# Prologue reordering, PE warm-up and early activation-table load, output path moved one frame earlier, and a PE-transposed tail for the last two slots

A Trainium2 kernel in raw Bass, reviewed for correctness before it was run.

## The reference

~~~python
import numpy as np
import jax
import jax.numpy as jnp
def _softmax(x, axis=-1):
    return jax.nn.softmax(x, axis=axis)
def _gelu(x):
    return jax.nn.gelu(x, approximate=True)
def _silu(x):
    return jax.nn.silu(x)
def _sigmoid(x):
    return jax.nn.sigmoid(x)
def _layernorm(x, axis=-1, eps=1e-05):
    m = jnp.mean(x, axis=axis, keepdims=True)
    v = jnp.var(x, axis=axis, keepdims=True)
    return (x - m) / jnp.sqrt(v + eps)
def _scatter_add(tgt, idx, src, axis=0):
    return tgt.at[idx].add(src)
def _segment_sum(src, seg, n):
    return jax.ops.segment_sum(src, seg, n)
kernel_name = 'mk_adj_resnorm_d1_adj_r2_10e70f'
def setup_inputs(seed: int=0):
    np.random.seed(seed)
    _w = jnp.asarray
    def _rec_inputs():
        import jax
        import jax.numpy as jnp
        _gk = jax.random.key(seed)
        x = 7.22e-05 + 1 * jax.random.normal(jax.random.fold_in(_gk, 1), (64, 128, 256), jnp.float32)
        _a = jax.random.bernoulli(jax.random.fold_in(_gk, 2), 0.125, (128, 128))
        _a = jnp.logical_or(_a, jnp.swapaxes(_a, -1, -2))
        _a = jnp.logical_or(_a, jnp.eye(128, dtype=bool))
        _af = _a.astype(jnp.float32)
        _af = _af * jax.random.uniform(jax.random.fold_in(_gk, 3), (128, 128), jnp.float32, 0.05, 0.00390622)
        adj = _af
        return (x, adj)
    x, adj = _rec_inputs()
    def _L0_gnn_setup():
        import jax, jax.numpy as jnp
        import numpy as np
        B, N, D, T = (64, 128, 256, 3)
        def _lin(v, W, b):
            return jnp.einsum('...i,oi->...o', v, W) + b
        key = jax.random.key(seed)
        ks = jax.random.split(key, 12)
        s2 = 1.0 / np.sqrt(2 * D)
        s1 = 1.0 / np.sqrt(D)
        return {'x': jax.random.normal(ks[0], (B, N, D), jnp.float32), 'in_mat': jax.random.uniform(ks[1], (N, N), jnp.float32) / N, 'out_mat': jax.random.uniform(ks[2], (N, N), jnp.float32) / N, 'w3_w': jax.random.normal(ks[3], (D, 2 * D), jnp.float32) * s2, 'w3_b': jnp.zeros((D,), jnp.float32), 'u3_w': jax.random.normal(ks[4], (D, D), jnp.float32) * s1, 'u3_b': jnp.zeros((D,), jnp.float32), 'w4_w': jax.random.normal(ks[5], (D, 2 * D), jnp.float32) * s2, 'w4_b': jnp.zeros((D,), jnp.float32), 'w5_w': jax.random.normal(ks[6], (D, 2 * D), jnp.float32) * s2, 'w5_b': jnp.zeros((D,), jnp.float32), 'u5_w': jax.random.normal(ks[7], (D, D), jnp.float32) * s1, 'u5_b': jnp.zeros((D,), jnp.float32)}
    _L0_gnn_all = _L0_gnn_setup()
    _L0_gnn_in = {k: v for k, v in _L0_gnn_all.items() if k in ('w3_w', 'w3_b', 'u3_w', 'u3_b', 'w4_w', 'w4_b', 'w5_w', 'w5_b', 'u5_w', 'u5_b')}
    del _L0_gnn_all
    return {'x': x, 'adj': adj, 'L0_gnn_w3_w': _L0_gnn_in['w3_w'], 'L0_gnn_w3_b': _L0_gnn_in['w3_b'], 'L0_gnn_u3_w': _L0_gnn_in['u3_w'], 'L0_gnn_u3_b': _L0_gnn_in['u3_b'], 'L0_gnn_w4_w': _L0_gnn_in['w4_w'], 'L0_gnn_w4_b': _L0_gnn_in['w4_b'], 'L0_gnn_w5_w': _L0_gnn_in['w5_w'], 'L0_gnn_w5_b': _L0_gnn_in['w5_b'], 'L0_gnn_u5_w': _L0_gnn_in['u5_w'], 'L0_gnn_u5_b': _L0_gnn_in['u5_b']}
def reference(x, adj, L0_gnn_w3_w, L0_gnn_w3_b, L0_gnn_u3_w, L0_gnn_u3_b, L0_gnn_w4_w, L0_gnn_w4_b, L0_gnn_w5_w, L0_gnn_w5_b, L0_gnn_u5_w, L0_gnn_u5_b):
    import jax
    import jax.numpy as jnp
    def _L0_gnn_ref(x, in_mat, out_mat, w3_w, w3_b, u3_w, u3_b, w4_w, w4_b, w5_w, w5_b, u5_w, u5_b):
        import jax, jax.numpy as jnp
        import numpy as np
        B, N, D, T = (64, 128, 256, 3)
        def _lin(v, W, b):
            return jnp.einsum('...i,oi->...o', v, W) + b
        h = x
        for _ in range(T):
            a_in = jnp.einsum('nm,bmd->bnd', in_mat, h)
            a_out = jnp.einsum('nm,bmd->bnd', out_mat, h)
            av = jnp.concatenate([a_in, a_out], axis=-1)
            z = jax.nn.sigmoid(_lin(av, w3_w, w3_b) + _lin(h, u3_w, u3_b))
            r = jax.nn.sigmoid(_lin(av, w4_w, w4_b) + _lin(h, u3_w, u3_b))
            hv = jnp.tanh(_lin(av, w5_w, w5_b) + _lin(r * h, u5_w, u5_b))
            h = (1.0 - z) * h + z * hv
        return h
    x = _layernorm(x + _L0_gnn_ref(x, adj, adj, L0_gnn_w3_w, L0_gnn_w3_b, L0_gnn_u3_w, L0_gnn_u3_b, L0_gnn_w4_w, L0_gnn_w4_b, L0_gnn_w5_w, L0_gnn_w5_b, L0_gnn_u5_w, L0_gnn_u5_b), axis=-1)
    return x
_drawn_inputs = setup_inputs
def setup_inputs(seed=0):
    import zlib
    import numpy as np
    out = dict(_drawn_inputs(seed))
    spreads = {'L0_gnn_w3_b': (0.0, 0.442),
     'L0_gnn_u3_b': (0.0, 0.387),
     'L0_gnn_w4_b': (0.0, 0.8),
     'L0_gnn_w5_b': (0.0, 0.1),
     'L0_gnn_u5_b': (0.0, 0.1)}
    factors = {'L0_gnn_w4_w': 3.296}
    for name, (base, spread) in spreads.items():
        noise = np.random.default_rng([zlib.crc32(name.encode()), seed]).standard_normal(out[name].shape)
        drawn = base * np.exp(spread * noise) if base else spread * noise
        out[name] = jnp.asarray(drawn.astype(out[name].dtype))
    for name, factor in factors.items():
        out[name] = (out[name] * factor).astype(out[name].dtype)
    return out
~~~

## The kernel before

This version passed the check below.

~~~python
from contextlib import ExitStack
import concourse.bass as bass
from concourse import mybir
F32 = mybir.dt.float32
F32R = mybir.dt.float32r
ALU = mybir.AluOpType
ACT = mybir.ActivationFunctionType
STEPS = 3
SLOTS = 4
P = 128
EPS = 1e-5
def build(nc, x, adj, w3_w, w3_b, u3_w, u3_b, w4_w, w4_b, w5_w, w5_b, u5_w, u5_b, out):
    B, N, D = x.shape
    ROWS = 512
    GB = ROWS // N
    C = D // P
    HB = GB // 2
    HALF = ROWS // 2
    FR = STEPS * SLOTS
    ROUNDS = B // (GB * SLOTS)
    BLK = 32
    QUADS = P // BLK
    NBLK = ROWS // BLK
    DMA = 16
    assert N == P and C == 2 and GB == 4 and ROUNDS * GB * SLOTS == B
    x_rows = x.rearrange("b n d -> n b d")
    x_blocks = x.rearrange("b n d -> (b n) d").rearrange("(k r) (c q f) -> q r c k f", r=BLK, c=C, f=BLK)
    out_rows = out.rearrange("b n d -> n b d")
    ctx = ExitStack()
    with ctx:
        def sb(name, shape, dt=F32):
            return ctx.enter_context(nc.sbuf_tensor(name, shape, dt))
        def ps(name):
            return ctx.enter_context(nc.psum_tensor(name, [P, 2, ROWS], F32))
        def sem(name):
            return ctx.enter_context(nc.semaphore(name))
        ident = sb("ident", [P, P])
        neg_half = sb("neg_half", [P, GB])
        wide = [sb(f"wide{k}", [P, C, 2 * D]) for k in range(3)]
        square = [sb(f"square{k}", [P, C, D]) for k in range(2)]
        wsum = [sb(f"wsum{k}", [P, C, D]) for k in range(3)]
        adj_in = sb("adj_in", [P, N])
        bias_rows = sb("bias_rows", [5 * C, P])
        bias_in = sb("bias_in", [P, 5, C])
        bias = sb("bias", [P, 3, C])
        wt_hi = [sb(f"wt_hi{k}", [P, C, D], F32R) for k in range(5)]
        wt_lo = [sb(f"wt_lo{k}", [P, C, D], F32R) for k in range(5)]
        adjT = sb("adjT", [P, N])
        W3, W4, W5, U3, U5 = range(5)
        BZ, BR, BV = range(3)
        xT = [sb(f"xT{q}", [P, C, ROWS]) for q in range(SLOTS)]
        hT = [sb(f"hT{q}", [P, C, ROWS]) for q in range(SLOTS)]
        hn = [sb(f"hn{q}", [P, C, GB, P]) for q in range(SLOTS)]
        stats = [sb(f"stats{q}", [P, GB, 6]) for q in range(SLOTS)]
        meanvar = [sb(f"meanvar{q}", [P, GB, 2]) for q in range(SLOTS)]
        var_eps = [sb(f"var_eps{q}", [P, GB]) for q in range(SLOTS)]
        neg_mean = [sb(f"neg_mean{q}", [P, GB]) for q in range(SLOTS)]
        rstd = [sb(f"rstd{q}", [P, GB]) for q in range(SLOTS)]
        shift = [sb(f"shift{q}", [P, GB]) for q in range(SLOTS)]
        x_in = [sb(f"x_in{k}", [P, GB, D]) for k in range(2)]
        x_blk = [sb(f"x_blk{k}", [P, C, NBLK, BLK]) for k in range(2)]
        hb = [sb(f"hb{k}", [P, C, GB, QUADS, BLK]) for k in range(2)]
        z = [sb(f"z{k}", [P, C, ROWS]) for k in range(2)]
        y = [sb(f"y{k}", [P, GB, D]) for k in range(2)]
        hT_hi = sb("hT_hi", [P, C, ROWS], F32R)
        hT_lo = sb("hT_lo", [P, C, ROWS], F32R)
        aT_hi = sb("aT_hi", [P, C, ROWS], F32R)
        aT_lo = sb("aT_lo", [P, C, ROWS], F32R)
        u_sb = sb("u_sb", [P, C, ROWS])
        rh = sb("rh", [P, C, ROWS])
        rh_hi = sb("rh_hi", [P, C, ROWS], F32R)
        rh_lo = sb("rh_lo", [P, C, ROWS], F32R)
        dz = sb("dz", [P, C, ROWS])
        ps_v, ps_uz, ps_a, ps_r = ps("ps_v"), ps("ps_uz"), ps("ps_a"), ps("ps_r")
        def f32(t):
            return t.bitcast(F32)
        def half(t, h):
            return t[:, :, h * HALF:(h + 1) * HALF]
        def by_chunk(bank):
            return bank.rearrange("p (c r) -> p c r", c=C)
        def by_batch(bank):
            return bank.rearrange("p (b d) -> p b d", b=HB)
        w_loaded = [sem(f"w_loaded{k}") for k in range(5)]
        adj_loaded, bias_loaded = sem("adj_loaded"), sem("bias_loaded")
        ident_zero, ident_ready, neg_half_ready = sem("ident_zero"), sem("ident_ready"), sem("neg_half_ready")
        adjT_ready = sem("adjT_ready")
        wsum_ready, bias_ready = sem("wsum_ready"), sem("bias_ready")
        bias_transposed, bias_copied = sem("bias_transposed"), sem("bias_copied")
        adj_transposed = sem("adj_transposed")
        wt_transposed, wt_hi_ready, wt_lo_ready = sem("wt_transposed"), sem("wt_hi_ready"), sem("wt_lo_ready")
        x_loaded = [sem(f"x_loaded{k}") for k in range(2)]
        blocks_loaded = [sem(f"blocks_loaded{k}") for k in range(2)]
        stored = [sem(f"stored{k}") for k in range(2)]
        xT_ready = [sem(f"xT_ready{q}") for q in range(SLOTS)]
        xh_ready = [sem(f"xh_ready{q}") for q in range(SLOTS)]
        moved = [sem(f"moved{q}") for q in range(SLOTS)]
        stats_ready = [sem(f"stats_ready{q}") for q in range(SLOTS)]
        meanvar_ready = [sem(f"meanvar_ready{q}") for q in range(SLOTS)]
        var_eps_ready = [sem(f"var_eps_ready{q}") for q in range(SLOTS)]
        neg_mean_ready = [sem(f"neg_mean_ready{q}") for q in range(SLOTS)]
        rstd_ready = [sem(f"rstd_ready{q}") for q in range(SLOTS)]
        shift_ready = [sem(f"shift_ready{q}") for q in range(SLOTS)]
        normed = [sem(f"normed{q}") for q in range(SLOTS)]
        hb_ready = sem("hb_ready")
        y_transposed = sem("y_transposed")
        hT_hi_ready = sem("hT_hi_ready")
        hT_lo_ready = sem("hT_lo_ready")
        a_ready = sem("a_ready")
        a_hi_ready = sem("a_hi_ready")
        a_lo_ready = sem("a_lo_ready")
        u_ready = sem("u_ready")
        u_copied = sem("u_copied")
        rpre_ready = sem("rpre_ready")
        rsum_ready = sem("rsum_ready")
        r_ready = sem("r_ready")
        zpre_ready = sem("zpre_ready")
        z_ready = sem("z_ready")
        rh_ready = sem("rh_ready")
        rh_hi_ready = sem("rh_hi_ready")
        rh_lo_ready = sem("rh_lo_ready")
        vpre_ready = sem("vpre_ready")
        v_ready = sem("v_ready")
        d_ready = sem("d_ready")
        zd_ready = sem("zd_ready")
        h_ready = sem("h_ready")
        pool_passed, dve_passed = sem("pool_passed"), sem("dve_passed")
        def frames(i, j):
            return FR * i + (j + 1)
        def moves(i, j):
            return QUADS ** 2 * DMA * (STEPS * i + j // SLOTS + 1)
        def turn(i, q):
            return SLOTS // 2 * i + (q // 2 + 1)
        def frame_before(i, j):
            return (i, j - 1) if j > 0 else (i - 1, FR - 1)
        def h_of(j):
            return xT[j] if j < SLOTS else hT[j % SLOTS]
        PREPARED = (U3, W4, W3, W5, U5)
        wt_bank = {U3: ps_r[:, 0, :], W4: ps_v[:, 0, :], W3: ps_v[:, 1, :], W5: ps_a[:, 0, :], U5: ps_a[:, 1, :]}
        adj_bank = ps_r[:, 1, 0:N]
        bias_bank = ps_r[:, 1, N:N + 5 * C]
        block = ctx.enter_context(nc.Block())
        @block.sync
        def _(sp):
            def load_blocks(i, q):
                for f in range(QUADS):
                    sp.dma_start(x_blk[q % 2][f * BLK:(f + 1) * BLK, :, :, :],
                                 x_blocks[f, :, :, bass.ds((SLOTS * i + q) * NBLK, NBLK), :])\
                      .then_inc(blocks_loaded[q % 2], DMA)
            def load_rows(i, q):
                sp.dma_start(x_in[q % 2][:, :, :],
                             x_rows[:, bass.ds((SLOTS * i + q) * GB, GB), :]).then_inc(x_loaded[q % 2], DMA)
            def load(i, q):
                oi, oq = (i, q - 2) if q >= 2 else (i - 1, q + 2)
                sp.wait_ge(xT_ready[oq], oi + 1)
                load_blocks(i, q)
                sp.wait_ge(a_ready, 2 * frames(oi, oq))
                load_rows(i, q)
            def move(i, j):
                sp.wait_ge(hb_ready, frames(i, j))
                for n in range(QUADS):
                    for f in range(QUADS):
                        sp.dma_start(hn[j % SLOTS][n * BLK:(n + 1) * BLK, :, :, f * BLK:(f + 1) * BLK],
                                     hb[j % 2][f * BLK:(f + 1) * BLK, :, :, n, :]).then_inc(moved[j % SLOTS], DMA)
            def store(i, q):
                sp.wait_ge(normed[q], GB * (i + 1))
                sp.dma_start(out_rows[:, bass.ds((SLOTS * i + q) * GB, GB), :],
                             y[q % 2][:, :, :]).then_inc(stored[q % 2], DMA)
            def frame(i, j, carry):
                if j < 2:
                    load(i, j + 2)
                if carry and 1 <= j <= SLOTS:
                    store(i - 1, j - 1)
                if carry or j > 0:
                    move(*frame_before(i, j))
            for k in range(2):
                sp.sem_inc(stored[k], DMA)
            wide_in = [w3_w, w4_w, w5_w]
            sp.dma_start(adj_in[:, :], adj).then_inc(adj_loaded, DMA)
            load_blocks(0, 0)
            load_rows(0, 0)
            for k in (W4, W3, W5):
                sp.dma_start(wide[k][:, :, :],
                             wide_in[k].rearrange("(c p) i -> p c i", p=P)).then_inc(w_loaded[k], DMA)
            load_blocks(0, 1)
            load_rows(0, 1)
            EARLY = SLOTS + 1
            for j in range(EARLY):
                frame(0, j, False)
            with sp.Fori(1, ROUNDS) as i:
                load(i, 0)
                load(i, 1)
                for j in range(EARLY, FR):
                    frame(i - 1, j, True)
                for j in range(EARLY):
                    frame(i, j, True)
            last = ROUNDS - 1
            for j in range(EARLY, FR):
                frame(last, j, True)
            for q in range(SLOTS - 1):
                store(last, q)
            for hf in range(2):
                part = slice(hf * HB, (hf + 1) * HB)
                sp.wait_ge(normed[SLOTS - 1], GB * last + HB * (hf + 1))
                sp.dma_start(out_rows[:, B - GB + hf * HB:B - GB + (hf + 1) * HB, :],
                             y[1][:, part, :]).then_inc(stored[1], DMA)
            sp.wait_ge(stored[0], DMA * (SLOTS // 2 * ROUNDS + 1))
            sp.wait_ge(stored[1], DMA * (SLOTS // 2 * ROUNDS + 2))
        @block.tensor
        def _(pe):
            def product(dst, lhs_hi, lhs_lo, rhs_hi, rhs_lo, first, last):
                nc.tensor.matmul(dst, lhs_lo, rhs_hi, start=first, stop=False, skip_group_check=True)
                nc.tensor.matmul(dst, lhs_hi, rhs_lo, start=False, stop=False, skip_group_check=True)
                return nc.tensor.matmul(dst, lhs_hi, rhs_hi, start=False, stop=last, skip_group_check=True)
            def dense(dst, k, oc, hi, lo, start, stop):
                for kc in range(C):
                    cols = slice(oc * P, (oc + 1) * P)
                    done = product(dst[:, oc, :], wt_hi[k][:, kc, cols], wt_lo[k][:, kc, cols],
                                   hi[:, kc, :], lo[:, kc, :], start and kc == 0, stop and kc == C - 1)
                return done
            def aggregate(i, j):
                q = j % SLOTS
                if j < SLOTS:
                    pe.wait_ge(x_loaded[q % 2], DMA * turn(i, q))
                else:
                    pe.wait_ge(moved[q], moves(i, j - SLOTS))
                for hf in range(2):
                    bank = by_chunk(ps_a[:, hf, :])
                    for bb in range(HB):
                        b = hf * HB + bb
                        for c in range(C):
                            h_nodes = x_in[q % 2][:, b, c * P:(c + 1) * P] if j < SLOTS else hn[q][:, c, b, :]
                            done = nc.tensor.matmul(bank[:, c, bb * N:(bb + 1) * N], h_nodes,
                                                    adjT[:, :], start=True, stop=True)
                    done.then_inc(a_ready, 1)
            def u_product(i, j):
                pe.wait_ge(hT_hi_ready, C * frames(i, j))
                pe.wait_ge(hT_lo_ready, C * frames(i, j))
                for oc in range(C):
                    dense(ps_uz, U3, oc, hT_hi, hT_lo, True, True).then_inc(u_ready, 1)
            def first_half(i, j):
                aggregate(i, j)
                pe.wait_ge(z_ready, C * frames(*frame_before(i, j)))
                u_product(i, j)
            def gate_r(i, j):
                pe.wait_ge(a_hi_ready, 2 * frames(i, j))
                pe.wait_ge(a_lo_ready, 2 * frames(i, j))
                for oc in range(C):
                    dense(ps_r, W4, oc, aT_hi, aT_lo, True, True).then_inc(rpre_ready, 1)
            def gate_z(i, j):
                for oc in range(C):
                    pe.wait_ge(u_copied, C * frames(i, j) - 1 + oc)
                    dense(ps_uz, W3, oc, aT_hi, aT_lo, False, True).then_inc(zpre_ready, 1)
            def value(i, j, carry):
                for oc in range(C):
                    if carry or j > 0:
                        pe.wait_ge(d_ready, C * frames(*frame_before(i, j)) - 1 + oc)
                    dense(ps_v, W5, oc, aT_hi, aT_lo, True, False)
            def second_half(i, j, carry):
                gate_r(i, j)
                gate_z(i, j)
                value(i, j, carry)
            def candidate(i, j):
                pe.wait_ge(rh_hi_ready, C * frames(i, j))
                pe.wait_ge(rh_lo_ready, C * frames(i, j))
                for oc in range(C):
                    dense(ps_v, U5, oc, rh_hi, rh_lo, False, True).then_inc(vpre_ready, 1)
            def transpose_weight(k):
                if k in (U3, U5):
                    pe.wait_ge(w_loaded[k], DMA)
                    src = square[k - U3]
                else:
                    pe.wait_ge(wsum_ready, (W4, W3, W5).index(k) + 1)
                    src = wsum[k]
                dst = wt_bank[k].rearrange("p (c o) -> p c o", c=C)
                for kc in range(C):
                    for oc in range(C):
                        done = nc.tensor.transpose(dst[:, kc, oc * P:(oc + 1) * P],
                                                   src[:, oc, kc * P:(kc + 1) * P], ident[:, :])
                done.then_inc(wt_transposed, 1)
            def weight_ready(k):
                pe.wait_ge(wt_hi_ready, PREPARED.index(k) + 1)
                pe.wait_ge(wt_lo_ready, PREPARED.index(k) + 1)
            def first_round():
                pe.wait_ge(ident_ready, 1)
                pe.wait_ge(adj_loaded, DMA)
                nc.tensor.transpose(adj_bank, adj_in[:, :], ident[:, :]).then_inc(adj_transposed, 1)
                transpose_weight(U3)
                pe.wait_ge(adjT_ready, 1)
                aggregate(0, 0)
                transpose_weight(W4)
                weight_ready(U3)
                u_product(0, 0)
                pe.wait_ge(bias_loaded, 5 * DMA)
                nc.tensor.transpose(bias_bank, bias_rows[:, :],
                                    ident[0:5 * C, 0:5 * C]).then_inc(bias_transposed, 1)
                transpose_weight(W3)
                weight_ready(W4)
                pe.wait_ge(bias_copied, 1)
                gate_r(0, 0)
                transpose_weight(W5)
                weight_ready(W3)
                gate_z(0, 0)
                transpose_weight(U5)
                weight_ready(W5)
                value(0, 0, False)
                weight_ready(U5)
                first_half(0, 1)
                candidate(0, 0)
                for j in range(1, FR):
                    second_half(0, j, False)
                    if j < FR - 1:
                        first_half(0, j + 1)
                        candidate(0, j)
            first_round()
            with pe.Fori(1, ROUNDS) as i:
                first_half(i, 0)
                candidate(i - 1, FR - 1)
                for j in range(FR):
                    second_half(i, j, True)
                    if j < FR - 1:
                        first_half(i, j + 1)
                        candidate(i, j)
            last, q = ROUNDS - 1, SLOTS - 1
            candidate(last, FR - 1)
            for c in range(C):
                pe.wait_ge(h_ready, C * frames(last, FR - 1) - 1 + c)
                for b in range(GB):
                    done = nc.tensor.transpose(by_batch(ps_r[:, b // HB, :])[:, b % HB, c * P:(c + 1) * P],
                                               hT[q][:, c, b * N:(b + 1) * N], ident[:, :])
                    if c == C - 1 and b % HB == HB - 1:
                        done.then_inc(y_transposed, 1)
        @block.scalar
        def _(act):
            def split_first_half(i, j):
                for hf in range(2):
                    a_high(i, j, hf)
                copy_u(i, j)
            def a_high(i, j, hf):
                act.wait_ge(a_ready, 2 * frames(i, j) - 1 + hf)
                nc.scalar.copy(half(aT_hi, hf), by_chunk(ps_a[:, hf, :])).then_inc(a_hi_ready, 1)
            def h_high(i, j, c):
                if j < SLOTS:
                    act.wait_ge(xT_ready[j], i + 1)
                else:
                    act.wait_ge(h_ready, C * frames(i, j - SLOTS) - 1 + c)
                nc.scalar.copy(hT_hi[:, c, :], h_of(j)[:, c, :]).then_inc(hT_hi_ready, 1)
            def copy_u(i, j):
                for oc in range(C):
                    act.wait_ge(u_ready, C * frames(i, j) - 1 + oc)
                    nc.scalar.copy(u_sb[:, oc, :], ps_uz[:, oc, :]).then_inc(u_copied, 1)
            def tanh_v(i, j):
                for oc in range(C):
                    act.wait_ge(vpre_ready, C * frames(i, j) - 1 + oc)
                    nc.scalar.activation(ps_v[:, oc, :], ps_v[:, oc, :], ACT.Tanh,
                                         bias=bias[:, BV, oc:oc + 1]).then_inc(v_ready, 1)
            def normalise(i, q):
                act.wait_ge(shift_ready[q], i + 1)
                act.wait_ge(stored[q % 2], DMA * turn(i, q))
                for b in range(GB):
                    nc.scalar.activation(y[q % 2][:, b, :].rearrange("p (c f) -> p c f", c=C),
                                         hn[q][:, :, b, :], ACT.Identity, bias=shift[q][:, b:b + 1],
                                         scale=rstd[q][:, b:b + 1]).then_inc(normed[q], 1)
            def frame(i, j, carry, following):
                if carry or j > 0:
                    tanh_v(*frame_before(i, j))
                if carry and j < SLOTS:
                    normalise(i - 1, j)
                for oc in range(C):
                    if following:
                        h_high(*following, oc)
                    act.wait_ge(rsum_ready, C * frames(i, j) - 1 + oc)
                    nc.scalar.activation(ps_r[:, oc, :], ps_r[:, oc, :], ACT.Sigmoid,
                                         bias=bias[:, BR, oc:oc + 1]).then_inc(r_ready, 1)
                for oc in range(C):
                    act.wait_ge(zpre_ready, C * frames(i, j) - 1 + oc)
                    if (carry or j >= 2) and oc == 0:
                        act.wait_ge(zd_ready, C * frames(i, j - 2))
                    nc.scalar.activation(z[j % 2][:, oc, :], ps_uz[:, oc, :], ACT.Sigmoid,
                                         bias=bias[:, BZ, oc:oc + 1]).then_inc(z_ready, 1)
                    act.wait_ge(rh_ready, C * frames(i, j) - 1 + oc)
                    nc.scalar.copy(rh_hi[:, oc, :], rh[:, oc, :]).then_inc(rh_hi_ready, 1)
                if following:
                    split_first_half(*following)
            def weight_high(k):
                act.wait_ge(wt_transposed, PREPARED.index(k) + 1)
                nc.scalar.copy(wt_hi[k][:, :, :], wt_bank[k].rearrange("p (c o) -> p c o", c=C))\
                  .then_inc(wt_hi_ready, 1)
            act.dma_start(square[0][:, :, :], u3_w.rearrange("(c p) i -> p c i", p=P)).then_inc(w_loaded[U3], DMA)
            act.dma_start(square[1][:, :, :], u5_w.rearrange("(c p) i -> p c i", p=P)).then_inc(w_loaded[U5], DMA)
            for n, b in enumerate((w3_b, u3_b, w4_b, w5_b, u5_b)):
                act.dma_start(bias_rows[C * n:C * (n + 1), :], b.rearrange("(c p) -> c p", p=P)).then_inc(bias_loaded, DMA)
            act.wait_ge(adj_transposed, 1)
            nc.scalar.copy(adjT[:, :], adj_bank).then_inc(adjT_ready, 1)
            weight_high(U3)
            for c in range(C):
                h_high(0, 0, c)
            for hf in range(2):
                a_high(0, 0, hf)
            weight_high(W4)
            copy_u(0, 0)
            act.wait_ge(bias_transposed, 1)
            nc.scalar.copy(bias_in[:, :, :], bias_bank.rearrange("p (n c) -> p n c", c=C)).then_inc(bias_copied, 1)
            weight_high(W3)
            weight_high(W5)
            weight_high(U5)
            act.wait_ge(bias_ready, 3)
            for j in range(FR - 1):
                frame(0, j, False, (0, j + 1))
            with act.Fori(1, ROUNDS) as i:
                frame(i - 1, FR - 1, False, (i, 0))
                for j in range(FR - 1):
                    frame(i, j, True, (i, j + 1))
            last = ROUNDS - 1
            frame(last, FR - 1, False, None)
            normalise(last, 0)
            tanh_v(last, FR - 1)
            normalise(last, 1)
            normalise(last, 2)
            q = SLOTS - 1
            act.wait_ge(stored[1], DMA * turn(last, q))
            for hf in range(2):
                act.wait_ge(shift_ready[q], last + 1 + hf)
                for b in range(hf * HB, (hf + 1) * HB):
                    nc.scalar.activation(y[1][:, b, :], by_batch(ps_r[:, hf, :])[:, b % HB, :], ACT.Identity,
                                         bias=shift[q][:, b:b + 1], scale=rstd[q][:, b:b + 1]).then_inc(normed[q], 1)
        @block.vector
        def _(dve):
            def statistics(i, q):
                dve.wait_ge(moved[q], moves(i, FR - SLOTS + q))
                for b in range(GB):
                    nc.vector.bn_stats(stats[q][:, b, :], hn[q][:, :, b, :]).then_inc(stats_ready[q], 1)
                dve.wait_ge(stats_ready[q], GB * (i + 1))
                dve.sem_inc(dve_passed, 1)
                for b in range(GB):
                    nc.vector.bn_aggr(meanvar[q][:, b, :], stats[q][:, b, :]).then_inc(meanvar_ready[q], 1)
            def transpose_x(i, q):
                dve.wait_ge(blocks_loaded[q % 2], QUADS * DMA * turn(i, q))
                nc.vector.transpose(xT[q][:, :, :].rearrange("p c r -> p (c r)"),
                                    x_blk[q % 2][:, :, :, :].rearrange("p c k f -> p (c k f)")).then_inc(xT_ready[q], 1)
            def transpose_blocks(i, j, again):
                dve.wait_ge(h_ready, C * frames(i, j))
                if again:
                    bi, bj = (i, j - 2) if j >= 2 else (i - 1, j - 2 + FR)
                    dve.wait_ge(moved[bj % SLOTS], moves(bi, bj))
                nc.vector.transpose(hb[j % 2][:, :, :, :, :].rearrange("p c b n f -> p (c b n f)"),
                                    hT[j % SLOTS][:, :, :].rearrange("p c r -> p (c r)")).then_inc(hb_ready, 1)
            def a_low(i, j, hf):
                dve.wait_ge(a_hi_ready, 2 * frames(i, j) - 1 + hf)
                nc.vector.tensor_tensor(half(aT_lo, hf), by_chunk(ps_a[:, hf, :]), f32(half(aT_hi, hf)),
                                        ALU.subtract).then_inc(a_lo_ready, 1)
            def v_minus_h(i, j, c):
                dve.wait_ge(v_ready, C * frames(i, j) - 1 + c)
                nc.vector.tensor_tensor(dz[:, c, :], ps_v[:, c, :], h_of(j)[:, c, :],
                                        ALU.subtract).then_inc(d_ready, 1)
            def times_z(i, j, c):
                dve.wait_ge(d_ready, C * frames(i, j) - 1 + c)
                nc.vector.tensor_tensor(dz[:, c, :], dz[:, c, :], z[j % 2][:, c, :],
                                        ALU.mult).then_inc(zd_ready, 1)
            def new_h(i, j, c):
                dve.wait_ge(zd_ready, C * frames(i, j) - 1 + c)
                base = h_of(j)
                if j >= FR - SLOTS:
                    base = xT[j % SLOTS]
                    dve.wait_ge(xh_ready[j % SLOTS], i + 1)
                nc.vector.tensor_tensor(hT[j % SLOTS][:, c, :], dz[:, c, :], base[:, c, :],
                                        ALU.add).then_inc(h_ready, 1)
            def add_u(i, j, c):
                dve.wait_ge(rpre_ready, C * frames(i, j) - 1 + c)
                dve.wait_ge(u_copied, C * frames(i, j) - 1 + c)
                nc.vector.tensor_tensor(ps_r[:, c, :], ps_r[:, c, :], u_sb[:, c, :],
                                        ALU.add).then_inc(rsum_ready, 1)
            def times_r(i, j, c):
                dve.wait_ge(r_ready, C * frames(i, j) - 1 + c)
                nc.vector.tensor_tensor(rh[:, c, :], ps_r[:, c, :], h_of(j)[:, c, :],
                                        ALU.mult).then_inc(rh_ready, 1)
            def rh_low(i, j, c):
                dve.wait_ge(rh_hi_ready, C * frames(i, j) - 1 + c)
                nc.vector.tensor_tensor(rh_lo[:, c, :], rh[:, c, :], f32(rh_hi[:, c, :]),
                                        ALU.subtract).then_inc(rh_lo_ready, 1)
            def h_low(i, j, c):
                dve.wait_ge(hT_hi_ready, C * frames(i, j) - 1 + c)
                nc.vector.tensor_tensor(hT_lo[:, c, :], h_of(j)[:, c, :], f32(hT_hi[:, c, :]),
                                        ALU.subtract).then_inc(hT_lo_ready, 1)
            def frame(i, j, carry, following):
                before = carry or j > 0
                if following and following[1] < SLOTS:
                    transpose_x(*following)
                if before:
                    bi, bj = frame_before(i, j)
                    v_minus_h(bi, bj, 0)
                    times_z(bi, bj, 0)
                    v_minus_h(bi, bj, 1)
                    new_h(bi, bj, 0)
                    times_z(bi, bj, 1)
                add_u(i, j, 0)
                if before:
                    new_h(bi, bj, 1)
                add_u(i, j, 1)
                for c in range(C):
                    if following:
                        h_low(*following, c)
                    times_r(i, j, c)
                rh_low(i, j, 0)
                rh_low(i, j, 1)
                if before:
                    transpose_blocks(bi, bj, carry or bj >= 2)
                if j == FR - 1:
                    statistics(i, 0)
                elif carry and j < SLOTS - 1:
                    statistics(i - 1, j + 1)
                if following:
                    for hf in range(2):
                        a_low(*following, hf)
            def sum_halves(k):
                dve.wait_ge(w_loaded[k], DMA)
                nc.vector.tensor_tensor(wsum[k][:, :, :], wide[k][:, :, 0:D], wide[k][:, :, D:2 * D],
                                        ALU.add).then_inc(wsum_ready, 1)
            def weight_low(k):
                dve.wait_ge(wt_hi_ready, PREPARED.index(k) + 1)
                nc.vector.tensor_tensor(wt_lo[k][:, :, :], wt_bank[k].rearrange("p (c o) -> p c o", c=C),
                                        f32(wt_hi[k][:, :, :]), ALU.subtract).then_inc(wt_lo_ready, 1)
            transpose_x(0, 0)
            weight_low(U3)
            for c in range(C):
                h_low(0, 0, c)
            sum_halves(W4)
            for hf in range(2):
                a_low(0, 0, hf)
            weight_low(W4)
            sum_halves(W3)
            dve.wait_ge(bias_copied, 1)
            for b, (l, r) in ((BZ, (0, 1)), (BR, (2, 1)), (BV, (3, 4))):
                nc.vector.tensor_tensor(bias[:, b, :], bias_in[:, l, :], bias_in[:, r, :],
                                        ALU.add).then_inc(bias_ready, 1)
            weight_low(W3)
            sum_halves(W5)
            weight_low(W5)
            weight_low(U5)
            for j in range(FR - 1):
                frame(0, j, False, (0, j + 1))
            with dve.Fori(1, ROUNDS) as i:
                frame(i - 1, FR - 1, True, (i, 0))
                for j in range(FR - 1):
                    frame(i, j, True, (i, j + 1))
            last = ROUNDS - 1
            frame(last, FR - 1, True, None)
            statistics(last, 1)
            v_minus_h(last, FR - 1, 0)
            times_z(last, FR - 1, 0)
            new_h(last, FR - 1, 0)
            v_minus_h(last, FR - 1, 1)
            times_z(last, FR - 1, 1)
            new_h(last, FR - 1, 1)
            statistics(last, 2)
            q = SLOTS - 1
            for hf in range(2):
                dve.wait_ge(y_transposed, hf + 1)
                for b in range(hf * HB, (hf + 1) * HB):
                    nc.vector.bn_stats(stats[q][:, b, :],
                                       by_batch(ps_r[:, hf, :])[:, b % HB, :]).then_inc(stats_ready[q], 1)
                dve.wait_ge(stats_ready[q], GB * last + HB * (hf + 1))
                for b in range(hf * HB, (hf + 1) * HB):
                    nc.vector.bn_aggr(meanvar[q][:, b, :], stats[q][:, b, :]).then_inc(meanvar_ready[q], 1)
        @block.gpsimd
        def _(pool):
            def add_x(i, q):
                pool.wait_ge(h_ready, C * frames(i, FR - 2 * SLOTS + q))
                nc.gpsimd.tensor_tensor(xT[q][:, :, :], xT[q][:, :, :], hT[q][:, :, :],
                                        ALU.add).then_inc(xh_ready[q], 1)
            def scale_and_shift(i, q, part=slice(0, GB), nth=1, in_loop=True):
                pool.wait_ge(meanvar_ready[q], GB * i + part.stop)
                if in_loop:
                    pool.sem_inc(pool_passed, 1)
                nc.gpsimd.tensor_scalar(var_eps[q][:, part], meanvar[q][:, part, 1], EPS, None,
                                        ALU.add).then_inc(var_eps_ready[q], 1)
                nc.gpsimd.tensor_scalar(neg_mean[q][:, part], meanvar[q][:, part, 0], -1.0, None,
                                        ALU.mult).then_inc(neg_mean_ready[q], 1)
                pool.wait_ge(var_eps_ready[q], i + nth)
                nc.gpsimd.tensor_tensor(rstd[q][:, part], var_eps[q][:, part], neg_half[:, part],
                                        ALU.pow).then_inc(rstd_ready[q], 1)
                pool.wait_ge(rstd_ready[q], i + nth)
                pool.wait_ge(neg_mean_ready[q], i + nth)
                nc.gpsimd.tensor_tensor(shift[q][:, part], neg_mean[q][:, part], rstd[q][:, part],
                                        ALU.mult).then_inc(shift_ready[q], 1)
            nc.gpsimd.memset(ident[:, :], 0.0).then_inc(ident_zero, 1)
            pool.wait_ge(ident_zero, 1)
            nc.gpsimd.affine_select(out=ident[:, :], in_=ident[:, :], compare_op=ALU.not_equal, fill=1.0,
                                    base=0, pattern=[[-1, P]], channel_multiplier=1).then_inc(ident_ready, 1)
            nc.gpsimd.memset(neg_half[:, :], -0.5).then_inc(neg_half_ready, 1)
            pool.wait_ge(neg_half_ready, 1)
            for q in range(SLOTS):
                add_x(0, q)
            with pool.Fori(1, ROUNDS) as i:
                for q in range(SLOTS):
                    scale_and_shift(i - 1, q)
                for q in range(SLOTS):
                    add_x(i, q)
            last = ROUNDS - 1
            for q in range(SLOTS - 1):
                scale_and_shift(last, q, in_loop=False)
            for hf in range(2):
                scale_and_shift(last, SLOTS - 1, slice(hf * HB, (hf + 1) * HB), hf + 1, in_loop=False)
_INS = ["x", "adj", "L0_gnn_w3_w", "L0_gnn_w3_b", "L0_gnn_u3_w", "L0_gnn_u3_b", "L0_gnn_w4_w", "L0_gnn_w4_b",
        "L0_gnn_w5_w", "L0_gnn_w5_b", "L0_gnn_u5_w", "L0_gnn_u5_b"]
def kernel(**inputs):
    import numpy as np
    import concourse.bacc as bacc
    from concourse.bass_utils import run_bass_kernel_spmd
    nc = bacc.Bacc("TRN2", target_bir_lowering=False, num_devices=1)
    arrays, args = {}, []
    for name in _INS:
        a = np.ascontiguousarray(inputs[name])
        arrays[f"in_{name}"] = a
        args.append(nc.dram_tensor(f"in_{name}", a.shape, mybir.dt.from_np(a.dtype), kind="ExternalInput").ap())
    args.append(nc.dram_tensor("out", inputs["x"].shape, F32, kind="ExternalOutput").ap())
    build(nc, *args)
    result = run_bass_kernel_spmd(nc, [arrays], core_ids=[0])
    return result.results[0]["out"]
~~~

## The change

The change shortens the start and the end of the kernel. At the start, PE runs dummy transposes and ScalarE runs a tiny Sigmoid while the first DMAs are in flight, and the first loads, splits and transposes are reordered to match the order in which PE needs them. In the steady state, statistics, normalisation and stores each run one frame earlier. In the last round, slot 2 joins slot 3 in reaching its output layout through PE transposes into a free PSUM tensor, so the final SBUF-to-SBUF block move disappears.

~~~diff
--- before.py
+++ after.py
@@ -21,8 +21,9 @@
     BLK = 32
     QUADS = P // BLK
     NBLK = ROWS // BLK
     DMA = 16
+    WARM_UP = 24
     assert N == P and C == 2 and GB == 4 and ROUNDS * GB * SLOTS == B
     x_rows = x.rearrange("b n d -> n b d")
     x_blocks = x.rearrange("b n d -> (b n) d").rearrange("(k r) (c q f) -> q r c k f", r=BLK, c=C, f=BLK)
     out_rows = out.rearrange("b n d -> n b d")
@@ -38,8 +39,9 @@
         neg_half = sb("neg_half", [P, GB])
         wide = [sb(f"wide{k}", [P, C, 2 * D]) for k in range(3)]
         square = [sb(f"square{k}", [P, C, D]) for k in range(2)]
         wsum = [sb(f"wsum{k}", [P, C, D]) for k in range(3)]
+        table_probe = sb("table_probe", [P, GB])
         adj_in = sb("adj_in", [P, N])
         bias_rows = sb("bias_rows", [5 * C, P])
         bias_in = sb("bias_in", [P, 5, C])
         bias = sb("bias", [P, 3, C])
@@ -167,24 +169,28 @@
                              y[q % 2][:, :, :]).then_inc(stored[q % 2], DMA)
             def frame(i, j, carry):
                 if j < 2:
                     load(i, j + 2)
-                if carry and 1 <= j <= SLOTS:
-                    store(i - 1, j - 1)
+                if carry and j < SLOTS:
+                    store(i - 1, j)
                 if carry or j > 0:
                     move(*frame_before(i, j))
             for k in range(2):
                 sp.sem_inc(stored[k], DMA)
             wide_in = [w3_w, w4_w, w5_w]
             sp.dma_start(adj_in[:, :], adj).then_inc(adj_loaded, DMA)
+            load_rows(0, 0)
             load_blocks(0, 0)
-            load_rows(0, 0)
             for k in (W4, W3, W5):
                 sp.dma_start(wide[k][:, :, :],
                              wide_in[k].rearrange("(c p) i -> p c i", p=P)).then_inc(w_loaded[k], DMA)
+                if k == W4:
+                    for n, b in enumerate((w3_b, u3_b, w4_b, w5_b, u5_b)):
+                        sp.dma_start(bias_rows[C * n:C * (n + 1), :],
+                                     b.rearrange("(c p) -> c p", p=P)).then_inc(bias_loaded, DMA)
             load_blocks(0, 1)
             load_rows(0, 1)
-            EARLY = SLOTS + 1
+            EARLY = SLOTS
             for j in range(EARLY):
                 frame(0, j, False)
             with sp.Fori(1, ROUNDS) as i:
                 load(i, 0)
@@ -193,9 +199,9 @@
                     frame(i - 1, j, True)
                 for j in range(EARLY):
                     frame(i, j, True)
             last = ROUNDS - 1
-            for j in range(EARLY, FR):
+            for j in range(EARLY, FR - 1):
                 frame(last, j, True)
             for q in range(SLOTS - 1):
                 store(last, q)
             for hf in range(2):
@@ -281,8 +287,10 @@
                 pe.wait_ge(wt_hi_ready, PREPARED.index(k) + 1)
                 pe.wait_ge(wt_lo_ready, PREPARED.index(k) + 1)
             def first_round():
                 pe.wait_ge(ident_ready, 1)
+                for _ in range(WARM_UP):
+                    nc.tensor.transpose(ps_uz[:, 0, 0:P], ident[:, :], ident[:, :])
                 pe.wait_ge(adj_loaded, DMA)
                 nc.tensor.transpose(adj_bank, adj_in[:, :], ident[:, :]).then_inc(adj_transposed, 1)
                 transpose_weight(U3)
                 pe.wait_ge(adjT_ready, 1)
@@ -319,17 +327,23 @@
                     second_half(i, j, True)
                     if j < FR - 1:
                         first_half(i, j + 1)
                         candidate(i, j)
-            last, q = ROUNDS - 1, SLOTS - 1
+            def output(q, c, dst):
+                for b in range(GB):
+                    done = nc.tensor.transpose(by_batch(dst[:, b // HB, :])[:, b % HB, c * P:(c + 1) * P],
+                                               hT[q][:, c, b * N:(b + 1) * N], ident[:, :])
+                    if c == C - 1 and b % HB == HB - 1:
+                        done.then_inc(y_transposed, 1)
+            last = ROUNDS - 1
+            pe.wait_ge(a_lo_ready, 2 * frames(last, FR - 1))
+            for c in range(C):
+                pe.wait_ge(h_ready, C * frames(last, FR - 2) - 1 + c)
+                output(SLOTS - 2, c, ps_a)
             candidate(last, FR - 1)
             for c in range(C):
                 pe.wait_ge(h_ready, C * frames(last, FR - 1) - 1 + c)
-                for b in range(GB):
-                    done = nc.tensor.transpose(by_batch(ps_r[:, b // HB, :])[:, b % HB, c * P:(c + 1) * P],
-                                               hT[q][:, c, b * N:(b + 1) * N], ident[:, :])
-                    if c == C - 1 and b % HB == HB - 1:
-                        done.then_inc(y_transposed, 1)
+                output(SLOTS - 1, c, ps_r)
         @block.scalar
         def _(act):
             def split_first_half(i, j):
                 for hf in range(2):
@@ -362,10 +376,12 @@
                                          scale=rstd[q][:, b:b + 1]).then_inc(normed[q], 1)
             def frame(i, j, carry, following):
                 if carry or j > 0:
                     tanh_v(*frame_before(i, j))
-                if carry and j < SLOTS:
-                    normalise(i - 1, j)
+                if j == FR - 1:
+                    normalise(i, 0)
+                elif carry and j < SLOTS - 1:
+                    normalise(i - 1, j + 1)
                 for oc in range(C):
                     if following:
                         h_high(*following, oc)
                     act.wait_ge(rsum_ready, C * frames(i, j) - 1 + oc)
@@ -385,19 +401,19 @@
                 act.wait_ge(wt_transposed, PREPARED.index(k) + 1)
                 nc.scalar.copy(wt_hi[k][:, :, :], wt_bank[k].rearrange("p (c o) -> p c o", c=C))\
                   .then_inc(wt_hi_ready, 1)
             act.dma_start(square[0][:, :, :], u3_w.rearrange("(c p) i -> p c i", p=P)).then_inc(w_loaded[U3], DMA)
-            act.dma_start(square[1][:, :, :], u5_w.rearrange("(c p) i -> p c i", p=P)).then_inc(w_loaded[U5], DMA)
-            for n, b in enumerate((w3_b, u3_b, w4_b, w5_b, u5_b)):
-                act.dma_start(bias_rows[C * n:C * (n + 1), :], b.rearrange("(c p) -> c p", p=P)).then_inc(bias_loaded, DMA)
+            act.wait_ge(neg_half_ready, 1)
+            nc.scalar.activation(table_probe[:, :], neg_half[:, :], ACT.Sigmoid)
             act.wait_ge(adj_transposed, 1)
             nc.scalar.copy(adjT[:, :], adj_bank).then_inc(adjT_ready, 1)
             weight_high(U3)
+            for hf in range(2):
+                a_high(0, 0, hf)
             for c in range(C):
                 h_high(0, 0, c)
-            for hf in range(2):
-                a_high(0, 0, hf)
             weight_high(W4)
+            act.dma_start(square[1][:, :, :], u5_w.rearrange("(c p) i -> p c i", p=P)).then_inc(w_loaded[U5], DMA)
             copy_u(0, 0)
             act.wait_ge(bias_transposed, 1)
             nc.scalar.copy(bias_in[:, :, :], bias_bank.rearrange("p (n c) -> p n c", c=C)).then_inc(bias_copied, 1)
             weight_high(W3)
@@ -411,12 +427,16 @@
                 for j in range(FR - 1):
                     frame(i, j, True, (i, j + 1))
             last = ROUNDS - 1
             frame(last, FR - 1, False, None)
-            normalise(last, 0)
             tanh_v(last, FR - 1)
             normalise(last, 1)
-            normalise(last, 2)
+            q = SLOTS - 2
+            act.wait_ge(shift_ready[q], ROUNDS)
+            act.wait_ge(stored[0], DMA * turn(last, q))
+            for b in range(GB):
+                nc.scalar.activation(y[0][:, b, :], by_batch(ps_a[:, b // HB, :])[:, b % HB, :], ACT.Identity,
+                                     bias=shift[q][:, b:b + 1], scale=rstd[q][:, b:b + 1]).then_inc(normed[q], 1)
             q = SLOTS - 1
             act.wait_ge(stored[1], DMA * turn(last, q))
             for hf in range(2):
                 act.wait_ge(shift_ready[q], last + 1 + hf)
@@ -501,14 +521,14 @@
                         h_low(*following, c)
                     times_r(i, j, c)
                 rh_low(i, j, 0)
                 rh_low(i, j, 1)
-                if before:
+                if before and following:
                     transpose_blocks(bi, bj, carry or bj >= 2)
-                if j == FR - 1:
-                    statistics(i, 0)
-                elif carry and j < SLOTS - 1:
-                    statistics(i - 1, j + 1)
+                if j >= FR - 2:
+                    statistics(i, j - (FR - 2))
+                elif carry and j < SLOTS - 2:
+                    statistics(i - 1, j + 2)
                 if following:
                     for hf in range(2):
                         a_low(*following, hf)
             def sum_halves(k):
@@ -518,15 +538,15 @@
             def weight_low(k):
                 dve.wait_ge(wt_hi_ready, PREPARED.index(k) + 1)
                 nc.vector.tensor_tensor(wt_lo[k][:, :, :], wt_bank[k].rearrange("p (c o) -> p c o", c=C),
                                         f32(wt_hi[k][:, :, :]), ALU.subtract).then_inc(wt_lo_ready, 1)
+            weight_low(U3)
+            for hf in range(2):
+                a_low(0, 0, hf)
             transpose_x(0, 0)
-            weight_low(U3)
             for c in range(C):
                 h_low(0, 0, c)
             sum_halves(W4)
-            for hf in range(2):
-                a_low(0, 0, hf)
             weight_low(W4)
             sum_halves(W3)
             dve.wait_ge(bias_copied, 1)
             for b, (l, r) in ((BZ, (0, 1)), (BR, (2, 1)), (BV, (3, 4))):
@@ -543,25 +563,24 @@
                 for j in range(FR - 1):
                     frame(i, j, True, (i, j + 1))
             last = ROUNDS - 1
             frame(last, FR - 1, True, None)
-            statistics(last, 1)
-            v_minus_h(last, FR - 1, 0)
-            times_z(last, FR - 1, 0)
-            new_h(last, FR - 1, 0)
-            v_minus_h(last, FR - 1, 1)
-            times_z(last, FR - 1, 1)
-            new_h(last, FR - 1, 1)
-            statistics(last, 2)
-            q = SLOTS - 1
-            for hf in range(2):
-                dve.wait_ge(y_transposed, hf + 1)
+            def last_statistics(q, src, hf):
+                dve.wait_ge(y_transposed, 2 * (q - (SLOTS - 2)) + hf + 1)
                 for b in range(hf * HB, (hf + 1) * HB):
                     nc.vector.bn_stats(stats[q][:, b, :],
-                                       by_batch(ps_r[:, hf, :])[:, b % HB, :]).then_inc(stats_ready[q], 1)
+                                       by_batch(src[:, hf, :])[:, b % HB, :]).then_inc(stats_ready[q], 1)
                 dve.wait_ge(stats_ready[q], GB * last + HB * (hf + 1))
                 for b in range(hf * HB, (hf + 1) * HB):
                     nc.vector.bn_aggr(meanvar[q][:, b, :], stats[q][:, b, :]).then_inc(meanvar_ready[q], 1)
+            last_statistics(SLOTS - 2, ps_a, 0)
+            last_statistics(SLOTS - 2, ps_a, 1)
+            for c in range(C):
+                v_minus_h(last, FR - 1, c)
+                times_z(last, FR - 1, c)
+                new_h(last, FR - 1, c)
+            last_statistics(SLOTS - 1, ps_r, 0)
+            last_statistics(SLOTS - 1, ps_r, 1)
         @block.gpsimd
         def _(pool):
             def add_x(i, q):
                 pool.wait_ge(h_ready, C * frames(i, FR - 2 * SLOTS + q))
~~~

## The check

The check is the build for the chip, then a run in the instruction-level simulator with its race detector on. The run must end, and the outputs must be finite and agree with the reference within bounds. The ways it can end:

A. it passes
B. a data race: two accesses to the same memory (SBUF, PSUM or DRAM) that nothing orders, a PSUM bank conflict among them
C. a semaphore race: a wait that different increments can meet, or an increment or clear that is not ordered with a wait and can change what the wait sees
D. deadlock or hang: instructions wait on each other for ever, whether the build finds the cycle, the simulator stops, or the run times out
E. NaN or inf turns up in an output or on the way
F. wrong values: finite, but they differ from the reference by more than the check allows
G. a read of memory that was never written or still holds another tile's data, or an access out of bounds
H. the build refuses the kernel: no space, an operand or instruction that the hardware rules do not allow, or a check of the builder such as low-precision accumulation
I. the chip stops the program with an error

## The review, before the run

With these shapes FR=12, ROUNDS=4, GB=4 and C=2.

**Output pipeline, frame by frame.** DVE now runs `statistics(i, 0)` and `statistics(i, 1)` in frames 10 and 11, and slots 2 and 3 in frames 0 and 1 of the next round. Slot q needs the move of frame 8+q. Its `transpose_blocks` runs in DVE frame 9+q, one frame before the statistics wait. ACT normalises slot 0 in frame 11 and slots 1 to 3 in frames 0 to 2, each one frame after its statistics. Each slot gets four rounds of statistics; slot 0's first is now in the prologue and its last inside the loop.

**Reuse of `hn`.** `move(i+1, q)` overwrites what `normalise(i, q)` reads. SP issues that move in frame q+1. `store(i, q)`, which waits `normed[q]`, is issued in frame q, so the write stays behind the read. Slot 3's move falls in the next SP trip, still after its store.

**`y` and `stored`.** `turn(i,0)=2i+1` is the initial increment plus 2i earlier stores. In the last round slot 2 waits 128 = 16·(1+6+1), which `store(3,0)` completes. The final waits of 144 and 160 match 9 and 10 increments of 16. Only the two final half-stores overlap on one semaphore, and SP waits for their total.

**SP order with `EARLY = SLOTS`.** `load(i,0)` and `load(i,1)` now precede `move(i-1,3)`. The latest thing they wait for is `a_ready` of frame (i-1,3). That aggregate reads `x_in`, already loaded by `load(i-1,3)`, and needs no move from 3 onward. `store(i-1,0)` precedes `move(i-1,11)` and needs ACT frame (i-1,11), which needs DVE frame (i-1,10). No cycle appears.

**Dropped final move.** `if before and following` skips only `transpose_blocks(3,10)`. SP's `range(EARLY, FR - 1)` ends with `move(3,9)`, which `statistics(3,1)` needs (3072 = 12·256). Nothing waits for a twelfth move of slot 2.

**Slot 2 through `ps_a`.** PE waits `a_lo_ready` 96 before overwriting `ps_a`; ACT's read is already covered because each `a_low` waits `a_hi_ready`. The `h_ready` waits of 93 and 94 are the two chunks of frame (3,10), the 47th frame. `hT[2]` already includes `x`, since `new_h` uses the `xT` base for j ≥ 8.

`y_transposed` reaches 1, 2 for slot 2 and 3, 4 for slot 3, as `2 * (q - (SLOTS - 2)) + hf + 1` expects. Half 0 is signalled only after both chunks of its two batches. PE's remaining writes then go to the other bank, so DVE does not collide with PE. ACT reads `ps_a` after `shift_ready[2]` ≥ 4, hence after DVE's statistics on it.

**Tail order.** PE does `output(SLOTS - 2, …)` before `candidate(3,11)`. Its `h_ready` comes from DVE frame (3,11), which needs only `gate_r(3,11)` and earlier work up to those increments. DVE then takes the slot-2 statistics, and only afterwards waits for the tanh that the candidate feeds. This is acyclic. Pool sees `meanvar_ready[2]` = 12+4.

**Prologue.** DVE's chain `weight_low(U3)`, `a_low`, `transpose_x`, `h_low`, `sum_halves(W4)` matches ACT's new order (`a_high` before `h_high`). PE's aggregate precedes its wait for `wsum_ready`. W5 and U5 reuse `ps_a` only after `gate_r(0,0)` has waited for both `a_low` halves. The bias DMAs still total 5·16. The U5 load is issued later but keeps its own semaphore.

**Warm-up.** The transposes write `ps_uz[:, 0, 0:P]`, which nobody reads. `u_product` later overwrites it with `start=True` on the same engine, and `ident_ready` guards the source.

**Probe activation.** `neg_half_ready` guards its input, and `table_probe` has no reader. It relies on the default bias, which no earlier activation here did. SBUF use is near 170 KiB per partition, so the extra 16 bytes fit. PSUM stays at eight banks.

**Numerics.** The products are unchanged. Slot 2's last layout change uses the same fp32 PE transpose that slot 3 already used.

The place that deserves the least trust is the reordered SP stream around `load`, `store` and `move`, followed by the default-bias Sigmoid.

Chances: A 88%, B 4%, C 1%, D 3%, E 0.5%, F 1%, G 1%, H 1%, I 0.5%.

Forecast: A

## The result

The version passed the check.

## Which parts matter

Each of these was run through the same check:

- the change without its part at lines 285 to 331 (from `pe.wait_ge(adj_loaded, DMA)`) of the kernel before: deadlocked ("DeadlockException: Deadlock detected! / simulate(): machine quiescent with 34 timeline(s) still parked — deadlock: /   core 0 I-2767: parked on DeviceAcquire { device: Engine { engine: PE, component: WAIT_STAGE }, role: OTHER, parts: DeviceParts { mask: 65535, mode: 0 } }")
- the change without its part at lines 366 to 400 (from `if carry and j < SLOTS:`) of the kernel before: failed with a data race ("RaceCondition: Single-core race (core 0) / WRITE(bias_rows) without proper synchronization with prior op WRITE(bias_rows) that updates bias_loaded to 16, but this WRITE only waited on bias_loaded >= 0. Both are SDMA packets (numbered per (queue, engine) ring, over the whole run, in the order their producers registered them): prior is packets on HWDGE queue of Activation (qActDynamicHW) engines 0,1 (#2 on engine 0); current is packets on HWDGE queue of SP (qSPDynamicHW) engines 0,1 (#7 on engine 0): different DMA queues, and nothing but a waited semaphore")
- the change without its part at lines 527 to 564 (from `for hf in range(2):`) of the kernel before: failed with a data race ("RaceCondition: Single-core race (core 0) / READ(aT_lo) without proper synchronization with prior op WRITE(aT_lo) which is DVE instruction #28, but this READ is only synchronized with DVE instructions through #27. / Prior Instruction I-3751 : DVE TensorTensor wait:S[a_hi_ready]>=3 out=[dt.float32r@aT_lo_set:[[1024, 128], [512, 2], [1, 256]]] in=[dt.float32@ps_a_set:[[1024, 128], [1, 512]], dt.float32@aT_hi_set:[[1024, 128], [512, 2], [1, 256]]] op=AluOpType.subtract  update:S[a_lo_ready]++1")

## Why

With these shapes FR = 12, ROUNDS = 4, SLOTS = 4, GB = 4 and C = 2. The full change passed. Each of the three runs below removed one part and kept the rest, so each shows that the pieces of the change must go together.

**Tail on PE and DVE.** In DVE code order, `last_statistics(SLOTS - 2, ps_a, 0)` and `last_statistics(SLOTS - 2, ps_a, 1)` come before the final `v_minus_h`, `times_z` and `new_h`. The first of them waits for `y_transposed` ≥ 1. In the new PE code, `output(SLOTS - 2, c, ps_a)` stands before `candidate(last, FR - 1)`. It needs `h_ready` 93 and 94, the two chunks of frame (3,10), so DVE is fed before it must produce frame (3,11).

Without the PE part, PE first runs the candidate and then waits for `h_ready` ≥ 2·48 − 1 = 95. That increment stands in DVE's `new_h` for frame (3,11), after DVE's wait for `y_transposed` ≥ 1. PE's only `y_transposed` increments stand after its own wait, so each waits for the other. The run deadlocked. The message names only a PE wait stage; the rest of the cycle is read from the code.

**Overwriting `ps_a`.** `pe.wait_ge(a_lo_ready, 2 * frames(last, FR - 1))` waits for 96, the last DVE read of the aggregate. Each `a_low` had waited for ACT's `a_high`, so both readers are finished. ACT's last normalisation of slot 2 waits for `shift_ready[2]` ≥ 4, which follows all of DVE's statistics on `ps_a`. The wait repeats one that PE's own `gate_r(3, 11)` has already made for 96, so by the code the overwrite is ordered even without it (not run).

**Bias loads.** The five DMAs moved from ACT to SP, and PE still waits for `5 * DMA`. Without the ACT part, both queues loaded `bias_rows`, and the run failed with WRITE against WRITE.

That run also kept ACT's old order, `h_high` before `a_high`. DVE's new order has `a_low` before `transpose_x`. By the code, ACT would wait for `xT_ready[0]` before its `a_high`, while DVE waits for `a_hi_ready` before its `transpose_x`. The race was reported first, so that cycle was not run. The change keeps the two orders in step.

**`a_lo_ready` in the prologue.** Each frame must add exactly two. Without the part starting at the old `for hf in range(2):`, the new early `a_low` loop stays and the old one stays too. (That part also holds the new DVE tail; the run stopped long before it.) DVE's prologue is then 18 instructions instead of 16, and `a_lo_ready` is already 4.

Frame (0,0) adds `transpose_x`, two `add_u`, two pairs of `h_low` and `times_r`, and two `rh_low`: instructions 19 to 27. Number 28 is `a_low(0, 1, 0)`, whose wait is 2·2 − 1 = 3, as the message prints. PE's `gate_r(0, 1)` waits for 4, which the duplicate has already supplied. PE is ordered only through #27, the second `rh_low` that `candidate(0, 0)` awaited. The reported race fits exactly.

**Output one frame earlier.** `store(i, q)` waits for `normed[q]` in SP frame (i+1, q). The move that refills `hn[q]` comes one SP frame later, so the overwrite follows the reads. The dropped `transpose_blocks` and SP's `range(EARLY, FR - 1)` agree: the last move is `move(3,9)`, which brings `moved[1]` to the 3072 that `statistics(3, 1)` awaits.

**Not settled.** No run isolates the shifted output pipeline, the SP reordering, the warm-up or the probe activation. The three failing runs stop at a cycle of waits, a duplicated write and a count that no longer fits. They show that the parts belong together, not that each wait is necessary.

## On a chip

The simulator pass says nothing of whether the start-up gets faster: the Trainium skill's page "TensorE: Matmul & The Clock Gate" reports that transpose-mode work does not count as PE-busy in the same way, so 24 transposes may not open the clock gate. The gain from the early Sigmoid table load is likewise open, since no run on a chip is shown.

## The review in hindsight

The forecast was right. The deciding step was the tail order: "Its `h_ready` comes from DVE frame (3,11), which needs only `gate_r(3,11)` and earlier work up to those increments", together with `y_transposed` counted as 1, 2 and then 3, 4. The run without the PE part deadlocks exactly where that order is missing.

The closing remark put least trust in the SP stream and the default-bias Sigmoid. Neither showed up in the runs; the sensitive places were the PE/DVE tail, the moved bias loads and the count on `a_lo_ready`.

One line was thin. The prologue paragraph says that DVE's chain "matches ACT's new order" without saying that a mismatch would be a cycle between `xT_ready` and `a_hi_ready`. The conclusion stands, but that pairing deserved its own reasoning. The bias total of 5·16 was checked.

## What to carry to other kernels

When work moves between engines or within a prologue, check that the old copy is gone: a duplicated DMA raced on its destination, and a duplicated `a_low` pushed a counting semaphore two ahead, so a later wait passed early. When a consumer's wait moves ahead of its own later work, check that the producer's increment comes before the producer's wait for that work; the run without the PE tail deadlocked for this reason. Recount each counting semaphore from the first frame, because an extra increment in the prologue shifts every later wait on it.
